# A change to a kernel

A Trainium2 kernel in raw Bass. Each change is traced through the code before it is run; then its result is given, and at the end why.

## The inputs

The reference program's inputs, by name, type and shape:

~~~text
x: float32 [4, 256, 256]
ctx_512: float32 [4, 256, 64]
g_xattn: float32 [1]
g_ffn: float32 [1]
L0_xattn_W_k: float32 [64, 64]
L0_xattn_b_k: float32 [64]
L0_xattn_ln_gamma: float32 [256]
L0_xattn_ln_beta: float32 [256]
L0_ffn_gate_w: float32 [256, 8]
L0_ffn_gate_b: float32 [8]
L0_ffn_w1: float32 [8, 256, 1024]
L0_ffn_b1: float32 [8, 1024]
L0_ffn_w2: float32 [8, 1024, 256]
L0_ffn_b2: float32 [8, 256]
~~~

## The kernel

This version passes the check below. Parts that the changes do not touch are left out, as marked.

~~~python
from contextlib import ExitStack
import numpy as np
import concourse.bass as bass
from concourse import mybir
ALU = mybir.AluOpType
ACT = mybir.ActivationFunctionType
F32 = mybir.dt.float32
F16 = mybir.dt.float16
BF16 = mybir.dt.bfloat16
I32 = mybir.dt.int32
U32 = mybir.dt.uint32
P = 128
X_SCALE = 2.0 ** 10
W_SCALE = 2.0 ** 10
H_SCALE = 2.0 ** 6
LN_EPS = 1e-5
SIM_EPS = 1e-6
def gated_block(nc, x, ctx_kv, g_xattn, g_ffn, w_k, b_k, ln_gamma, ln_beta,
                gate_w, gate_b, w1, b1, w2, b2, out):
    B, S, D = x.shape
    C = ctx_kv.shape[2]
    E, _, F = w1.shape
    N = B * S
    TT = N // P
    HB = S // P
    DC = D // P
    FC = F // P
    KTOP = 2
    JT = N // P
    MAXT = (KTOP * N + E * (P - 1)) // P
    PAD = P
    STG = 3
    CH = DC * F
    assert DC * F == FC * D and S == D and HB == 2 and DC == 2 and FC == 8 and E == 8
    xn_rows = nc.dram_tensor("xn_rows", (N + PAD, D), F32).ap()
    es = ExitStack()
    with es:
        def sb(name, shape, dt):
            return es.enter_context(nc.sbuf_tensor(name, shape, dt))
        def sem(name):
            return es.enter_context(nc.semaphore(name))
        bank = [es.enter_context(nc.psum_tensor(f"bank{i}", [P, 512], F32)) for i in range(8)]
# ... lines 43 to 47 left out
        ctx_sb = sb("ctx_sb", [P, TT, C], F32)
        shared = sb("shared", [P, N], F32)
        ctxT = shared[0:C + 1, :]
        atrow = shared[:, 0:N // 2].rearrange("p (t r) -> p t r", t=HB * KTOP)
        atcol = shared[:, N // 2:N].rearrange("p (t v c) -> p t v c", t=HB * KTOP, v=2)
        wk_sb = sb("wk_sb", [C, C], F32)
        wkT = sb("wkT", [C + 1, C], F32)
        kvT = sb("kvT", [C, N], F32)
# ... lines 56 to 66 left out
        b1_sb = sb("b1_sb", [P, E * FC], F32)
        gates = sb("gates", [P, 2], F32)
        gslot = sb("gslot", [P, 1], F32)
        ident = sb("ident", [P, P], F32)
        before = sb("before", [P, P], BF16)
# ... lines 72 to 93 left out
        mask = sb("mask", [P, TT, KTOP, E], F32)
# ... lines 95 to 102 left out
        rcf = sb("rcf", [P, TT, KTOP, 2], F32)
        tokm = sb("tokm", [P, TT], F32)
        entw = sb("entw", [P, TT, KTOP], F32)
        iota_r = sb("iota_r", [P, P], F32)
        iota_p = sb("iota_p", [P, 1], F32)
        padid = sb("padid", [P, E * JT], F32)
        ids = sb("ids", [P, E * JT], I32)
        wts = sb("wts", [P, E * JT], F32)
        cnti = sb("cnti", [1, E], I32)
        cntr = sb("cntr", [1, E], I32)
        ntile = sb("ntile", [1, E], I32)
        ntf = sb("ntf", [1, E], F32)
        zer8 = sb("zer8", [1, E], F32)
        cend = sb("cend", [1, E], F32)
        cendi = sb("cendi", [1, E], I32)
        giota = sb("giota", [1, MAXT + 2], F32)
        past = sb("past", [1, MAXT + 2, E], F32)
        pastn = sb("pastn", [1, MAXT + 2, E], F32)
        eg = sb("eg", [1, MAXT + 2], F32)
        sg = sb("sg", [1, MAXT + 2], F32)
        col1 = sb("col1", [1, MAXT + 2], F32)
        col2 = sb("col2", [1, MAXT + 2], F32)
        coli = sb("coli", [1, MAXT + 2], I32)
        egi = sb("egi", [1, MAXT + 2], I32)
        gidx = sb("gidx", [P, 1], I32)
        sidx = sb("sidx", [P, 1], I32)
        wcur = sb("wcur", [P, 1], F32)
# ... lines 130 to 137 left out
        ctx_in = sem("ctx_in")
# ... lines 139 to 141 left out
        consts = sem("consts")
        wk_t = sem("wk_t")
        wkT_ok = sem("wkT_ok")
        b1_t = sem("b1_t")
        b1_ok = sem("b1_ok")
        ctx_t = sem("ctx_t")
        ctxT_ok = sem("ctxT_ok")
        kv_mm = sem("kv_mm")
        kv_ok = sem("kv_ok")
        kvT_mm = sem("kvT_mm")
        kvT_ok = sem("kvT_ok")
        gate_in = sem("gate_in")
        ident_ok = sem("ident_ok")
        ones_row = sem("ones_row")
# ... lines 156 to 178 left out
        mask_ok = sem("mask_ok")
        rank_mm = sem("rank_mm")
        slot_ok = sem("slot_ok")
        place_ok = sem("place_ok")
        place_mm = sem("place_mm")
        comb_ok = sem("comb_ok")
        comb_t = sem("comb_t")
# ... lines 186 to 191 left out
        plan_ok = sem("plan_ok")
        meta_ok = sem("meta_ok")
# ... lines 194 to 205 left out
        added = sem("added")
        ysb_free = sem("ysb_free")
        NSMALL = 5
        NCONST = 6
        STEPS = B + 2
        NW = 2 * E
        PEEL = 3
        EARLY = 4
        def w_dram(n):
            e, which = divmod(n, 2)
            src = w2 if which else w1
            return src[e].rearrange("(c p) n -> p c n", p=P)
        def w_stage(n, lo=0, hi=CH):
            return stage[:, n % STG, lo:hi]
        block = es.enter_context(nc.Block())
        @block.sync
        def _(sp):
            sp.dma_start(xs[:, 0:HB, :], x[0].rearrange("(h p) d -> p h d", p=P)).then_inc(x_in[0], 16)
            for b in range(1, B):
                sp.dma_start(xs[:, HB * b:HB * b + HB, :],
                             x[b].rearrange("(h p) d -> p h d", p=P)).then_inc(x_in[b], 16)
            sp.dma_start(gw[:, :, :], gate_w.rearrange("(c p) e -> p c e", p=P)).then_inc(gate_in, 16)
            sp.dma_start(gb[:, :], gate_b.partition_broadcast(P)).then_inc(gate_in, 16)
            sp.dma_start(b2_sb[:, :], b2).then_inc(gate_in, 16)
            def load_weights(n):
                if n >= STG:
                    sp.wait_ge(hi_ok, 4 * (n - STG + 1))
                    sp.wait_ge(lo_ok, 4 * (n - STG + 1))
                c = DC if n % 2 == 0 else FC
                sp.dma_start(w_stage(n).rearrange("p (c n) -> p c n", c=c), w_dram(n)).then_inc(w_in[n % STG], 16)
            for n in range(STG):
                load_weights(n)
            sp.wait_ge(consts, NCONST)
            sp.dma_start(xn_rows[N:N + PAD, :], zeros[:, :]).then_inc(pads_out, 16)
            sp.dma_start(out[N:N + PAD, :], zeros[:, :]).then_inc(pads_out, 16)
            for n in range(STG, NW):
                load_weights(n)
        @block.scalar
        def _(act):
            nc.scalar.preload_act_table(ACT.Exp)
            act.dma_start(ctx_sb[:, :, :], ctx_kv.rearrange("b (h p) c -> p (b h) c", p=P)).then_inc(ctx_in, 16)
            act.dma_start(wk_sb[:, :], w_k).then_inc(ctx_in, 16)
            act.dma_start(wkT[C:C + 1, :], b_k.unsqueeze(0)).then_inc(ctx_in, 16)
            act.dma_start(gates[:, 0:1], g_xattn.partition_broadcast(P)).then_inc(small_in, 16)
            act.dma_start(gates[:, 1:2], g_ffn.partition_broadcast(P)).then_inc(small_in, 16)
            act.dma_start(neggamma[:, :], ln_gamma.partition_broadcast(P)).then_inc(small_in, 16)
            act.dma_start(negbeta[:, :], ln_beta.partition_broadcast(P)).then_inc(small_in, 16)
            act.dma_start(b1_rows[:, :], b1.rearrange("e (c p) -> (e c) p", p=P)).then_inc(small_in, 16)
            act.wait_ge(wk_t, 1)
            nc.scalar.copy(wkT[0:C, :], bank[7][0:C, 0:C]).then_inc(wkT_ok, 1)
            for i in range(2):
                act.wait_ge(ctx_t, i + 1)
                nc.scalar.copy(ctxT[0:C, i * 512:i * 512 + 512], bank[i][0:C, :]).then_inc(ctxT_ok, 1)
            def kvT_copy(i):
                act.wait_ge(kvT_mm, i + 1)
                nc.scalar.copy(kvT[:, i * 512:i * 512 + 512], bank[5 - 2 * i][0:C, :]).then_inc(kvT_ok, 1)
            def x2T_copy(b):
                act.wait_ge(x2_t, b + 1)
                if b >= 1:
                    act.wait_ge(lg_mm, b)
                nc.scalar.copy(x2T[:, :, :].rearrange("p c s -> p (c s)"), bank[3][:, :]).then_inc(x2T_ok, 1)
            def normalise(b):
                act.wait_ge(rstd2_ok, b + 1)
                for h in range(HB):
                    i = HB * b + h
                    nc.scalar.activation(sim[:, b % 2, h, :], bank[4 + h][:, 0:S], ACT.Identity,
                                         bias=nmr[:, i:i + 1], scale=rstd[:, 1, i:i + 1]).then_inc(simn_ok, 1)
            def outT_copy(b):
                act.wait_ge(out_mm, b + 1)
                if b >= 1:
                    act.wait_ge(sim_mm, b)
                nc.scalar.mul(outT[:, :], bank[2][0:C, 0:S], float(D) ** -0.5).then_inc(outT_ok, 1)
            def exponentials(b):
                for h in range(HB):
                    i = HB * b + h
                    act.wait_ge(aff_ok, i + 1)
                    nc.scalar.activation(sim[:, b % 2, h, :], sim[:, b % 2, h, :], ACT.Exp,
                                         bias=negmax[:, i:i + 1], scale=-1.0,
                                         accum_out=esum[:, i:i + 1]).then_inc(exp_ok, 1)
            def second_exp(b):
                t = slice(HB * b, HB * b + HB)
                act.wait_ge(dif_ok, b + 1)
                nc.scalar.activation(e2[:, t], dif[:, t], ACT.Exp).then_inc(e2_ok, 1)
            def combT_copy(b):
                act.wait_ge(comb_t, b + 1)
                if b >= 1:
                    act.wait_ge(b2_mm, b)
                nc.scalar.copy(combT[:, :], bank[1][0:E, 0:HB * P]).then_inc(combT_ok, 1)
            def pT_copy(b):
                act.wait_ge(p_t, b + 1)
                if b >= 1:
                    act.wait_ge(out_mm, b)
                nc.scalar.copy(pT[:, :, :].rearrange("p c s -> p (c s)"), bank[0][:, :]).then_inc(pT_ok, 1)
            def high_part(n, q):
                if q == 0:
                    act.wait_ge(w_in[n % STG], 16 * (n // STG + 1))
                r = slice(q * CH // 4, (q + 1) * CH // 4)
                nc.scalar.activation(whi[:, n // 2, n % 2, r], w_stage(n)[:, r], ACT.Copy,
                                     scale=W_SCALE).then_inc(hi_ok, 1)
            def high_half(n):
                for q in range(4):
                    high_part(n, q)
            def store_normed(b):
                act.wait_ge(xn2_ok, HB * (b + 1))
                act.dma_start(xn_rows[b * S:b * S + S, :].rearrange("(h p) d -> p h d", p=P),
                              xn[:, HB * b:HB * b + HB, :]).then_inc(rows_out, 16)
            def store_residual(b):
                act.wait_ge(res_ok, b + 1)
                act.dma_start(out[b * S:b * S + S, :].rearrange("(h p) d -> p h d", p=P),
                              xs[:, HB * b:HB * b + HB, :]).then_inc(res_out, 16)
            def kv_copy(i):
                act.wait_ge(kv_mm, i + 1)
                nc.scalar.copy(kv[:, i * 4:i * 4 + 4, :].rearrange("p t c -> p (t c)"),
                               bank[4 + 2 * i][:, 0:4 * C]).then_inc(kv_ok, 1)
            kv_copy(0)
            pT_copy(0)
            kvT_copy(0)
            outT_copy(0)
            act.wait_ge(small_in, 16 * NSMALL)
            nc.scalar.activation(gates[:, :], gates[:, :], ACT.Tanh).then_inc(tanh_ok, 1)
            pT_copy(1)
            kvT_copy(1)
            kv_copy(1)
            act.wait_ge(b1_t, 1)
            nc.scalar.copy(b1_sb[:, :], bank[7][:, 0:E * FC]).then_inc(b1_ok, 1)
            high_half(0)
            for s in range(STEPS):
                if 0 <= s - 2 < B:
# ... lines 334 to 343 left out
                if s + 2 < B:
                    pT_copy(s + 2)
                if s == 0:
                    high_half(1)
                if s == 1:
                    high_half(2)
                if s == B:
                    combT_copy(0)
# ... lines 352 to 355 left out
            for b in range(1, B):
                store_residual(b)
            act.wait_ge(b1_ok, 1)
            act.wait_ge(plan_ok, 1)
            act.wait_ge(rows_out, 16 * B)
            nc.scalar.preload_act_table(ACT.Gelu_apprx_tanh)
            tile = act.alloc_register("act_tile")
            act.reg_mov(tile, 0)
            def token_high(n):
                act.wait_ge(xg_t, n)
                nc.scalar.activation(xhi[:, :, :].rearrange("p c t -> p (c t)"), bank[5][:, 0:D], ACT.Copy,
                                     scale=X_SCALE).then_inc(xhi_ok, 1)
# ... lines 368 to 401 left out
        def _(pool):
            pg = nc.gpsimd
            steps = [0]
            def link(ins):
                steps[0] += 1
                ins.then_inc(pool_step, 1)
                pool.wait_ge(pool_step, steps[0])
# ... lines 409 to 412 left out
            def deviation(k, b):
                t = slice(HB * b, HB * b + HB)
                return pg.tensor_tensor(rstd[:, k, t], veps[:, k, t], halfneg[:, 0:HB], ALU.pow)
            def normed(k, b):
                link(deviation(k, b))
                for i in range(HB * b, HB * b + HB):
                    ins = pg.tensor_scalar(xn[:, i, :], xs[:, i, :], mneg[:, k, i:i + 1], rstd[:, k, i:i + 1],
                                           ALU.add, ALU.mult)
                    ins.then_inc(xn1_ok if k == 0 else xn2_ok, 1)
# ... lines 422 to 425 left out
            pg.affine_select(out=before[:, :], in_=ones[:, :], compare_op=ALU.is_gt, fill=0.0, base=0,
                             pattern=[[1, P]], channel_multiplier=-1).then_inc(consts, 1)
            pg.memset(zeros[:, :], 0.0).then_inc(consts, 1)
            pg.iota(iota_e[:, :], [[1, E]], base=0, channel_multiplier=0,
                    allow_small_or_imprecise_dtypes=True).then_inc(consts, 1)
            pg.iota(giota[:, :], [[1, MAXT + 2]], base=0, channel_multiplier=0,
                    allow_small_or_imprecise_dtypes=True).then_inc(consts, 1)
            pg.iota(iota_r[:, :], [[1, P]], base=0, channel_multiplier=0,
                    allow_small_or_imprecise_dtypes=True).then_inc(consts, 1)
            pg.iota(iota_p[:, :], [[0, 1]], base=0, channel_multiplier=1,
                    allow_small_or_imprecise_dtypes=True).then_inc(consts, 1)
            link(pg.iota(tokm[:, :], [[P, TT]], base=-N, channel_multiplier=1,
                         allow_small_or_imprecise_dtypes=True))
            def place(b):
                pool.wait_ge(slot_ok, b + 1)
                if b == 0:
                    pool.wait_ge(kvT_mm, 2)
                    pool.wait_ge(kv_mm, 2)
                else:
                    pool.wait_ge(place_mm, b)
                for h in range(HB):
                    i = HB * b + h
                    for k in range(KTOP):
                        t = h * KTOP + k
                        pg.tensor_scalar(atrow[:, t, :], iota_r[:, :], rcf[:, i, k, 0:1], None, ALU.is_equal)
                        pg.tensor_scalar(atcol[:, t, 0, :], iota_r[:, 0:E * JT], rcf[:, i, k, 1:2],
                                         tokm[:, i:i + 1], ALU.is_equal, ALU.mult)
                        pg.tensor_scalar(atcol[:, t, 1, :], iota_r[:, 0:E * JT], rcf[:, i, k, 1:2],
                                         entw[:, i, k:k + 1], ALU.is_equal, ALU.mult).then_inc(place_ok, 1)
            def token_weights(b):
                t = slice(HB * b, HB * b + HB)
                link(pg.tensor_tensor(wmask[:, t, :, :].rearrange("p h k e -> p (h k) e"),
                                      mask[:, t, :, :].rearrange("p h k e -> p (h k) e"),
                                      wk2[:, t, :].rearrange("p h k -> p (h k)").unsqueeze(2).broadcast_to(
                                          [P, HB * KTOP, E]), ALU.mult))
                pg.tensor_tensor(comb[:, t, :], wmask[:, t, 0, :], wmask[:, t, 1, :], ALU.add).then_inc(comb_ok, 1)
            for s in range(STEPS):
                if s < B:
                    t = slice(HB * s, HB * s + HB)
                    pool.wait_ge(mv2_ok, s + 1)
                    link(deviation(1, s))
                    pg.tensor_tensor(nmr[:, t], mneg[:, 1, t], rstd[:, 1, t], ALU.mult).then_inc(rstd2_ok, 1)
                if 0 <= s - 1 < B:
                    pool.wait_ge(mv3_ok, s)
                    pool.wait_ge(p_t, s)
                    normed(2, s - 1)
                if 0 <= s - 2 < B:
                    place(s - 2)
                    token_weights(s - 2)
            pool.wait_ge(pads_out, 32)
            pool.wait_ge(rows_out, 16 * B)
            pool.wait_ge(plan_ok, 1)
            pool.wait_ge(meta_ok, 1)
            total = pool.value_load(cendi[0:1, E - 1:E], min_val=16, max_val=MAXT)
            def gather(g, first=False):
                col = pool.value_load(coli[0:1, bass.ds(g, 1)], min_val=0, max_val=E * JT - 1)
                if not first:
                    pool.wait_ge(xg_t, g)
                pg.tensor_copy(gidx[:, :], ids[:, bass.ds(col, 1)]
                               ).then_inc(gidx_ok, 1)
                pool.wait_ge(gidx_ok, 1)
                pool.indirect_dma_start(
                    out=xg[:, :], out_offset=None, in_=xn_rows,
                    in_offset=bass.IndirectOffsetOnAxis(gidx[:, :].bitcast(U32), 0)).then_inc(xg_in, 16)
                pool.sem_clear(gidx_ok)
            def add_rows(g, first=False):
                col = pool.value_load(coli[0:1, bass.ds(g, 1)], min_val=0, max_val=E * JT - 1)
                if not first:
# ... lines 494 to 516 left out
        def _(dve):
            v = nc.vector
            steps = [0]
            def link(ins):
                steps[0] += 1
                ins.then_inc(dve_step, 1)
                dve.wait_ge(dve_step, steps[0])
            def mark(ins):
                steps[0] += 1
                ins.then_inc(dve_step, 1)
            v.memset(ctxT[C:C + 1, :], 1.0).then_inc(ones_row, 1)
            mark(v.memset(zer8[:, :], 0.0))
            def tiles(b):
                return range(HB * b, HB * b + HB)
            def aggregate(k, b, eps, ready):
                t = slice(HB * b, HB * b + HB)
                dve.wait_ge(dve_step, steps[0])
                for i in tiles(b):
                    mark(v.bn_aggr(mv[:, k, i, :], st[:, k, i, :]))
                dve.wait_ge(dve_step, steps[0])
                mark(v.tensor_scalar(mneg[:, k, t], mv[:, k, t, 0], -1.0, None, ALU.mult))
                v.tensor_scalar(veps[:, k, t], mv[:, k, t, 1], eps, None, ALU.add).then_inc(ready, 1)
            def input_stats(b):
                dve.wait_ge(x_in[b], 16)
                for i in tiles(b):
                    mark(v.bn_stats(st[:, 0, i, :], xs[:, i, :]))
                aggregate(0, b, LN_EPS, mv1_ok)
            def sim_stats(b):
                for h in range(HB):
                    dve.wait_ge(sim_mm, HB * b + h + 1)
                    mark(v.bn_stats(st[:, 1, HB * b + h, :], bank[4 + h][:, 0:S]))
                aggregate(1, b, SIM_EPS, mv2_ok)
            def affine(b):
                dve.wait_ge(simn_ok, HB * (b + 1))
                link(v.tensor_tensor(sim[:, b % 2, :, :], sim[:, b % 2, :, :],
                                     neggamma[:, :].unsqueeze(1).broadcast_to([P, HB, S]), ALU.mult))
                for h in range(HB):
                    i = HB * b + h
                    v.tensor_tensor_reduce(sim[:, b % 2, h, :], sim[:, b % 2, h, :], negbeta[:, :], 1.0, 3.0e38,
                                           ALU.add, ALU.min, negmax[:, i:i + 1]).then_inc(aff_ok, 1)
            def residual(b):
                t = slice(HB * b, HB * b + HB)
                dve.wait_ge(exp_ok, HB * (b + 1))
                link(v.reciprocal(rsum[:, t], esum[:, t]))
                link(v.tensor_scalar(coef[:, t], rsum[:, t], gates[:, 0:1], None, ALU.mult))
                for h in range(HB):
                    i = HB * b + h
                    mark(v.scalar_tensor_tensor(out=xs[:, i, :], in0=sim[:, b % 2, h, :], scalar=coef[:, i:i + 1],
                                                in1=xs[:, i, :], op0=ALU.mult, op1=ALU.add))
                dve.wait_ge(dve_step, steps[0])
                for i in tiles(b):
                    mark(v.bn_stats(st[:, 2, i, :], xs[:, i, :]))
                aggregate(2, b, LN_EPS, mv3_ok)
            def top_two(b):
                t = slice(HB * b, HB * b + HB)
                dve.wait_ge(lg_mm, b + 1)
                link(v.tensor_tensor(lg[:, t, :], bank[6][:, 0:HB * E].rearrange("p (h e) -> p h e", h=HB),
                                     gb[:, :].unsqueeze(1).broadcast_to([P, HB, E]), ALU.add))
                for i in tiles(b):
                    mark(v.max(mx[:, i, :], lg[:, i, :]))
                dve.wait_ge(dve_step, steps[0])
                v.tensor_tensor(dif[:, t], mx[:, t, 1], mx[:, t, 0], ALU.subtract).then_inc(dif_ok, 1)
                for i in tiles(b):
                    mark(v.max_index(ix[:, i, :], mx[:, i, :], lg[:, i, :]))
                dve.wait_ge(dve_step, steps[0])
                link(v.tensor_copy(ixf[:, t, :], ix[:, t, 0:KTOP]))
                link(v.tensor_tensor(mask[:, t, :, :].rearrange("p h k e -> p (h k) e"),
                                     iota_e[:, :].unsqueeze(1).broadcast_to([P, HB * KTOP, E]),
                                     ixf[:, t, :].rearrange("p h k -> p (h k)").unsqueeze(2).broadcast_to(
                                         [P, HB * KTOP, E]), ALU.is_equal))
                v.tensor_tensor(mcount[:, t, :], mask[:, t, 0, :], mask[:, t, 1, :], ALU.add).then_inc(mask_ok, 1)
            def weights(b):
                t = slice(HB * b, HB * b + HB)
                dve.wait_ge(e2_ok, b + 1)
                link(v.tensor_scalar(den[:, t], e2[:, t], 1.0, None, ALU.add))
                link(v.reciprocal(wk2[:, t, 0], den[:, t]))
                link(v.tensor_tensor(wk2[:, t, 1], e2[:, t], wk2[:, t, 0], ALU.mult))
                mark(v.tensor_scalar(entw[:, t, :], wk2[:, t, :], gslot[:, 0:1], None, ALU.mult))
            def slots(b):
                t = slice(HB * b, HB * b + HB)
                dve.wait_ge(rank_mm, b + 1)
                link(v.tensor_tensor(rmask[:, t, :, :],
                                     bank[6][:, 32:32 + HB * E].rearrange("p (h e) -> p h e", h=HB).unsqueeze(2).broadcast_to(
                                         [P, HB, KTOP, E]),
                                     mask[:, t, :, :], ALU.mult))
                with nc.allow_low_precision(reason="whole numbers below 1024"):
                    link(v.tensor_reduce(ranki[:, t, :], rmask[:, t, :, :], mybir.AxisListType.X, ALU.add))
                mark(v.tensor_scalar(rc[:, t, :, 0], ranki[:, t, :], P - 1, None, ALU.bitwise_and))
                link(v.tensor_scalar(rhigh[:, t, :], ranki[:, t, :], 7, None, ALU.logical_shift_right))
                link(v.scalar_tensor_tensor(out=rc[:, t, :, 1], in0=ix[:, t, 0:KTOP].bitcast(I32), scalar=3,
                                            in1=rhigh[:, t, :], op0=ALU.logical_shift_left, op1=ALU.bitwise_or))
                v.tensor_copy(rcf[:, t, :, :], rc[:, t, :, :]).then_inc(slot_ok, 1)
            def bias_out(b):
                t = slice(HB * b, HB * b + HB)
                dve.wait_ge(b2_mm, b + 1)
                v.scalar_tensor_tensor(out=xs[:, t, :].rearrange("p h d -> p (h d)"), in0=bank[1][:, :],
                                       scalar=gates[:, 1:2], in1=xs[:, t, :].rearrange("p h d -> p (h d)"),
                                       op0=ALU.mult, op1=ALU.add).then_inc(res_ok, 1)
            def low_part(n, q):
                if q == 0:
                    dve.wait_ge(w_in[n % STG], 16 * (n // STG + 1))
                r = slice(q * CH // 4, (q + 1) * CH // 4)
                dve.wait_ge(hi_ok, 4 * n + q + 1)
                v.scalar_tensor_tensor(out=wlo[:, n // 2, n % 2, r], in0=w_stage(n)[:, r], scalar=W_SCALE,
                                       in1=whi[:, n // 2, n % 2, r], op0=ALU.mult,
                                       op1=ALU.subtract).then_inc(lo_ok, 1)
            for b in range(B):
                input_stats(b)
# ... lines 625 to 627 left out
            def low_half(n):
                for q in range(4):
                    low_part(n, q)
            for s in range(STEPS):
# ... lines 632 to 638 left out
                    low_half(0)
                if s == STEPS - 1:
                    bias_out(0)
                    low_half(2)
                if 0 <= s - 2 < B:
                    top_two(s - 2)
                if 0 <= s - 1 < B:
                    residual(s - 1)
                if s == STEPS - 2:
                    low_half(1)
                if 0 <= s - 2 < B:
                    weights(s - 2)
                    slots(s - 2)
            link(v.tensor_copy(cnti[:, :], bank[6][0:1, 64:64 + E]))
            link(v.tensor_scalar(cntr[:, :], cnti[:, :], P - 1, None, ALU.add))
            link(v.tensor_scalar(ntile[:, :], cntr[:, :], 7, None, ALU.logical_shift_right))
            link(v.tensor_copy(ntf[:, :], ntile[:, :]))
            link(v.tensor_tensor_scan(cend[:, :], ntf[:, :], zer8[:, :], 0.0, ALU.add, ALU.add))
            mark(v.tensor_copy(cendi[:, :], cend[:, :]))
            link(v.tensor_tensor(past[:, :, :], cend[:, :].unsqueeze(1).broadcast_to([1, MAXT + 2, E]),
                                 giota[:, :].unsqueeze(2).broadcast_to([1, MAXT + 2, E]), ALU.is_le))
            mark(v.tensor_tensor(pastn[:, :, :], past[:, :, :], ntf[:, :].unsqueeze(1).broadcast_to([1, MAXT + 2, E]),
                                 ALU.mult))
            link(v.tensor_reduce(eg[:, :], past[:, :, :], mybir.AxisListType.X, ALU.add))
            mark(v.tensor_scalar(egi[:, :], eg[:, :], float(FC), None, ALU.mult))
            link(v.tensor_reduce(sg[:, :], pastn[:, :, :], mybir.AxisListType.X, ALU.add))
            link(v.tensor_tensor(col1[:, :], giota[:, :], sg[:, :], ALU.subtract))
            link(v.scalar_tensor_tensor(out=col2[:, :], in0=eg[:, :], scalar=float(JT), in1=col1[:, :],
                                        op0=ALU.mult, op1=ALU.add))
            v.tensor_scalar(coli[:, :], col2[:, :], float(E * JT - 1), None, ALU.min).then_inc(plan_ok, 1)
            dve.wait_ge(place_mm, B)
            link(v.tensor_scalar(padid[:, :], bank[7][:, 0:E * JT], 0.0, iota_p[:, 0:1], ALU.is_equal, ALU.mult))
            v.tensor_copy(wts[:, :], bank[7][:, E * JT:2 * E * JT])
            v.scalar_tensor_tensor(out=ids[:, :], in0=bank[7][:, 0:E * JT], scalar=float(N), in1=padid[:, :],
                                   op0=ALU.add, op1=ALU.add).then_inc(meta_ok, 1)
            def token_low(n):
                dve.wait_ge(xhi_ok, n)
                v.scalar_tensor_tensor(out=xlo[:, :, :].rearrange("p c t -> p (c t)"), in0=bank[5][:, 0:D],
                                       scalar=X_SCALE, in1=xhi[:, :, :].rearrange("p c t -> p (c t)"),
                                       op0=ALU.mult, op1=ALU.subtract).then_inc(xlo_ok, 1)
            def expert_tile(chunk):
                g = dve.snap(tile, min_val=0, max_val=MAXT - 1)
                for q in range(FC // 2):
                    f = slice(2 * q, 2 * q + 2)
                    dve.wait_ge(act_ok, g * FC + 2 * q + 2)
                    v.tensor_scalar(hhi[:, f, :], hact[:, f, :], H_SCALE, None, ALU.mult).then_inc(hhi_ok, 1)
                    dve.wait_ge(hhi_ok, g * 4 + q + 1)
                    v.scalar_tensor_tensor(out=hlo[:, f, :], in0=hact[:, f, :], scalar=H_SCALE,
                                           in1=hhi[:, f, :], op0=ALU.mult, op1=ALU.subtract).then_inc(hsplit_ok, 1)
                token_low(g + 2)
                if chunk is not None:
                    for q in range(4):
                        low_part(chunk, q)
                dve.reg_add(tile, tile, 1)
            for b in range(1, B):
                bias_out(b)
            low_half(EARLY - 1)
            tile = dve.alloc_register("dve_tile")
            dve.reg_mov(tile, 0)
            token_low(1)
# ... lines 699 to 714 left out
        def _(pe):
            pe.wait_ge(ident_ok, 1)
            pe.wait_ge(ctx_in, 48)
            pe.transpose(bank[7][0:C, 0:C], wk_sb[:, :], ident[0:C, 0:C]).then_inc(wk_t, 1)
            for i in range(TT):
                t = pe.transpose(bank[i // 4][0:C, i % 4 * P:i % 4 * P + P], ctx_sb[:, i, :], ident[:, :])
                if i % 4 == 3:
                    t.then_inc(ctx_t, 1)
            pe.wait_ge(wkT_ok, 1)
            pe.wait_ge(ones_row, 1)
            def keys(i):
                pe.wait_ge(ctxT_ok, i + 1)
                pe.matmul(bank[5 - 2 * i][0:C, :], wkT[:, :], ctxT[:, i * 512:i * 512 + 512],
                          start=True, stop=True).then_inc(kvT_mm, 1)
            def values(i):
                pe.wait_ge(ctxT_ok, i + 1)
                for t in range(4):
                    m = pe.matmul(bank[4 + 2 * i][:, t * C:t * C + C], ctxT[:, (4 * i + t) * P:(4 * i + t + 1) * P],
                                  wkT[:, :], start=True, stop=True)
                m.then_inc(kv_mm, 1)
            def transpose_p(b):
                pe.wait_ge(xn1_ok, HB * (b + 1))
                if b == 0:
                    pe.wait_ge(ctxT_ok, 1)
                else:
                    pe.wait_ge(pT_ok, b)
                for h in range(HB):
                    for c in range(DC):
                        t = pe.transpose(bank[0][:, c * S + h * P:c * S + h * P + P],
                                         xn[:, HB * b + h, c * P:c * P + P], ident[:, :])
                t.then_inc(p_t, 1)
            def attend(b):
                pe.wait_ge(pT_ok, b + 1)
                pe.wait_ge(kv_ok, 1 + b // 2)
                if b >= 1:
                    pe.wait_ge(outT_ok, b)
                for c in range(DC):
                    m = pe.matmul(bank[2][0:C, 0:S], kv[:, HB * b + c, :], pT[:, c, :],
                                  start=(c == 0), stop=(c == DC - 1))
                m.then_inc(out_mm, 1)
            def similarities(b):
                pe.wait_ge(outT_ok, b + 1)
                pe.wait_ge(kvT_ok, 1 + b // 2)
                if b >= 1:
                    pe.wait_ge(simn_ok, HB * b)
                for h in range(HB):
                    pe.matmul(bank[4 + h][:, 0:S], outT[:, h * P:h * P + P], kvT[:, b * S:b * S + S],
                              start=True, stop=True).then_inc(sim_mm, 1)
            def logits(b):
                pe.wait_ge(xn2_ok, HB * (b + 1))
                if b == 0:
                    pe.wait_ge(kvT_ok, 2)
                    pe.wait_ge(gate_in, 48)
                else:
                    pe.wait_ge(x2T_ok, b)
                for h in range(HB):
                    for c in range(DC):
                        t = pe.transpose(bank[3][:, c * S + h * P:c * S + h * P + P],
                                         xn[:, HB * b + h, c * P:c * P + P], ident[:, :])
                t.then_inc(x2_t, 1)
                pe.wait_ge(x2T_ok, b + 1)
                if b == 0:
                    pe.wait_ge(kv_ok, 2)
                else:
                    pe.wait_ge(slot_ok, b)
                for h in range(HB):
                    for c in range(DC):
                        m = pe.matmul(bank[6][:, h * E:h * E + E], x2T[:, c, h * P:h * P + P], gw[:, c, :],
                                      start=(c == 0), stop=(c == DC - 1))
                m.then_inc(lg_mm, 1)
            def ranks(b):
                pe.wait_ge(mask_ok, b + 1)
                if b == 0:
                    pe.wait_ge(consts, NCONST)
                for h in range(HB):
                    i = HB * b + h
                    o = bank[6][:, 32 + h * E:32 + h * E + E]
                    m = pe.matmul(o, before[:, :], mcount[:, i, :], start=True, stop=(i == 0))
                    for k in range(i):
                        m = pe.matmul(o, ones[:, :], mcount[:, k, :], start=False, stop=(k == i - 1))
                if b == B - 1:
                    for k in range(TT):
                        m = pe.matmul(bank[6][:, 64:64 + E], ones[:, :], mcount[:, k, :],
                                      start=(k == 0), stop=(k == TT - 1))
                m.then_inc(rank_mm, 1)
            def place(b):
                pe.wait_ge(place_ok, HB * KTOP * (b + 1))
                if b == 0:
                    pe.wait_ge(b1_ok, 1)
                for t in range(HB * KTOP):
                    m = pe.matmul(bank[7][:, 0:2 * E * JT], atrow[:, t, :], atcol[:, t, :, :],
                                  start=(b == 0 and t == 0), stop=(b == B - 1 and t == HB * KTOP - 1))
                m.then_inc(place_mm, 1)
            def bias_rows(b):
                pe.wait_ge(comb_ok, b + 1)
                pe.wait_ge(ctxT_ok, 2)
                if b >= 1:
                    pe.wait_ge(res_ok, b)
                for h in range(HB):
                    t = pe.transpose(bank[1][0:E, h * P:h * P + P], comb[:, HB * b + h, :], ident[:, :])
                t.then_inc(comb_t, 1)
                pe.wait_ge(combT_ok, b + 1)
                for h in range(HB):
                    m = pe.matmul(bank[1][:, h * D:h * D + D], combT[:, h * P:h * P + P], b2_sb[:, :],
                                  start=True, stop=True)
                m.then_inc(b2_mm, 1)
            values(0)
            transpose_p(0)
            keys(0)
            attend(0)
            keys(1)
            similarities(0)
            transpose_p(1)
            values(1)
            pe.wait_ge(small_in, 16 * NSMALL)
            pe.transpose(bank[7][:, 0:E * FC], b1_rows[:, :], ident[0:E * FC, 0:E * FC]).then_inc(b1_t, 1)
            attend(1)
            for s in range(STEPS):
                if 0 <= s - 2 < B:
                    logits(s - 2)
                if 0 <= s - 3 < B:
                    place(s - 3)
                if s == STEPS - 1:
                    bias_rows(1)
                if 0 <= s - 2 < B:
                    ranks(s - 2)
                if s == B:
                    bias_rows(0)
                if s + 1 < B:
                    similarities(s + 1)
                if s + 2 < B:
                    transpose_p(s + 2)
                    attend(s + 2)
            place(B - 1)
            for b in range(2, B):
                bias_rows(b)
            pe.wait_ge(plan_ok, 1)
            tile = pe.alloc_register("pe_tile")
            pe.reg_mov(tile, 0)
            def transpose_tokens(n):
                pe.wait_ge(xg_in, n * 16)
                for c in range(DC):
                    t = pe.transpose(bank[5][:, c * P:c * P + P], xg[:, c * P:c * P + P], ident[:, :])
                t.then_inc(xg_t, 1)
# ... lines 859 to 899 left out
_INS = ['x', 'ctx_512', 'g_xattn', 'g_ffn', 'L0_xattn_W_k', 'L0_xattn_b_k', 'L0_xattn_ln_gamma', 'L0_xattn_ln_beta',
        'L0_ffn_gate_w', 'L0_ffn_gate_b', 'L0_ffn_w1', 'L0_ffn_b1', 'L0_ffn_w2', 'L0_ffn_b2']
def kernel(**inputs):
# ... lines 903 to 908 left out
    for name in _INS:
        a = _np.ascontiguousarray(inputs[name])
        arrays[f"in_{name}"] = a
        args.append(nc.dram_tensor(f"in_{name}", a.shape, _mybir.dt.from_np(a.dtype), kind="ExternalInput").ap())
    B, S, D = inputs['x'].shape
    out = nc.dram_tensor("out_rows", (B * S + 128, D), _mybir.dt.float32, kind="ExternalOutput").ap()
# ... lines 915 to 918 left out
~~~

## The check

Each version is built for the chip and then run in the instruction-level simulator with its race detector on. The run must end, and the outputs must be finite and agree with the reference within bounds. A version can fail by a data race, a semaphore race, a deadlock, NaN or inf, wrong values, a read of memory that it has not written, or a refusal by the build. The simulator fills memory that was never written with NaN and refuses most reads of bytes that still belong to an earlier tile. The race detector takes semaphore waits and drains, with what follows from them, as order. Queue order serves between TensorE's matmuls and transposes, except in the row-tile case below; on another engine it does not order a compute instruction's write after an earlier compute instruction's read, whatever the distance. It also counts as data races, when nothing orders them, two engines on one PSUM bank and 32-partition quadrant, reads included; two matmuls from different row tiles of one tiling mode into one bank and quadrant; and two Pool instructions in which different Q7 cores both read or both write the same 16 partitions, the cores being counted from each operand's start partition. A wait on an engine's compute instruction covers its earlier compute instructions. Most reads of SBUF or PSUM bytes last written under another tensor's name are refused, padding included.

## Change 1, to the kernel above

~~~diff
--- before.py
+++ after.py
@@ -108,9 +108,9 @@
         padid = sb("padid", [P, E * JT], F32)
         ids = sb("ids", [P, E * JT], I32)
         wts = sb("wts", [P, E * JT], F32)
-        cnti = sb("cnti", [1, E], I32)
         cntr = sb("cntr", [1, E], I32)
         ntile = sb("ntile", [1, E], I32)
+        ngap = sb("ngap", [1, E], F32)
         ntf = sb("ntf", [1, E], F32)
         zer8 = sb("zer8", [1, E], F32)
         cend = sb("cend", [1, E], F32)
@@ -118,12 +118,9 @@
         giota = sb("giota", [1, MAXT + 2], F32)
         past = sb("past", [1, MAXT + 2, E], F32)
         pastn = sb("pastn", [1, MAXT + 2, E], F32)
-        eg = sb("eg", [1, MAXT + 2], F32)
         sg = sb("sg", [1, MAXT + 2], F32)
         col1 = sb("col1", [1, MAXT + 2], F32)
-        col2 = sb("col2", [1, MAXT + 2], F32)
         coli = sb("coli", [1, MAXT + 2], I32)
-        egi = sb("egi", [1, MAXT + 2], I32)
         gidx = sb("gidx", [P, 1], I32)
         sidx = sb("sidx", [P, 1], I32)
         wcur = sb("wcur", [P, 1], F32)
@@ -179,7 +176,8 @@
         mask_ok = sem("mask_ok")
         rank_mm = sem("rank_mm")
         slot_ok = sem("slot_ok")
-        place_ok = sem("place_ok")
+        atrow_ok = sem("atrow_ok")
+        atcol_ok = sem("atcol_ok")
         place_mm = sem("place_mm")
         comb_ok = sem("comb_ok")
         comb_t = sem("comb_t")
@@ -206,7 +204,8 @@
         added = sem("added")
         ysb_free = sem("ysb_free")
         NSMALL = 5
-        NCONST = 6
+        KEYS = [(0, S, 5), (S, S, 3), (2 * S, 2 * S, 1)]
+        NCONST = 7
         STEPS = B + 2
         NW = 2 * E
         PEEL = 3
@@ -243,9 +242,9 @@
         @block.scalar
         def _(act):
             nc.scalar.preload_act_table(ACT.Exp)
-            act.dma_start(ctx_sb[:, :, :], ctx_kv.rearrange("b (h p) c -> p (b h) c", p=P)).then_inc(ctx_in, 16)
             act.dma_start(wk_sb[:, :], w_k).then_inc(ctx_in, 16)
             act.dma_start(wkT[C:C + 1, :], b_k.unsqueeze(0)).then_inc(ctx_in, 16)
+            act.dma_start(ctx_sb[:, :, :], ctx_kv.rearrange("b (h p) c -> p (b h) c", p=P)).then_inc(ctx_in, 16)
             act.dma_start(gates[:, 0:1], g_xattn.partition_broadcast(P)).then_inc(small_in, 16)
             act.dma_start(gates[:, 1:2], g_ffn.partition_broadcast(P)).then_inc(small_in, 16)
             act.dma_start(neggamma[:, :], ln_gamma.partition_broadcast(P)).then_inc(small_in, 16)
@@ -253,12 +252,13 @@
             act.dma_start(b1_rows[:, :], b1.rearrange("e (c p) -> (e c) p", p=P)).then_inc(small_in, 16)
             act.wait_ge(wk_t, 1)
             nc.scalar.copy(wkT[0:C, :], bank[7][0:C, 0:C]).then_inc(wkT_ok, 1)
-            for i in range(2):
+            def ctxT_copy(i):
                 act.wait_ge(ctx_t, i + 1)
-                nc.scalar.copy(ctxT[0:C, i * 512:i * 512 + 512], bank[i][0:C, :]).then_inc(ctxT_ok, 1)
+                nc.scalar.copy(ctxT[0:C, i * 512:i * 512 + 512], bank[1 + 5 * i][0:C, :]).then_inc(ctxT_ok, 1)
             def kvT_copy(i):
                 act.wait_ge(kvT_mm, i + 1)
-                nc.scalar.copy(kvT[:, i * 512:i * 512 + 512], bank[5 - 2 * i][0:C, :]).then_inc(kvT_ok, 1)
+                at, n, o = KEYS[i]
+                nc.scalar.copy(kvT[:, at:at + n], bank[o][0:C, 0:n]).then_inc(kvT_ok, 1)
             def x2T_copy(b):
                 act.wait_ge(x2_t, b + 1)
                 if b >= 1:
@@ -317,17 +317,16 @@
                 act.wait_ge(kv_mm, i + 1)
                 nc.scalar.copy(kv[:, i * 4:i * 4 + 4, :].rearrange("p t c -> p (t c)"),
                                bank[4 + 2 * i][:, 0:4 * C]).then_inc(kv_ok, 1)
+            ctxT_copy(0)
+            pT_copy(0)
             kv_copy(0)
-            pT_copy(0)
             kvT_copy(0)
             outT_copy(0)
+            ctxT_copy(1)
             act.wait_ge(small_in, 16 * NSMALL)
             nc.scalar.activation(gates[:, :], gates[:, :], ACT.Tanh).then_inc(tanh_ok, 1)
             pT_copy(1)
             kvT_copy(1)
-            kv_copy(1)
-            act.wait_ge(b1_t, 1)
-            nc.scalar.copy(b1_sb[:, :], bank[7][:, 0:E * FC]).then_inc(b1_ok, 1)
             high_half(0)
             for s in range(STEPS):
                 if 0 <= s - 2 < B:
@@ -344,8 +343,13 @@
                 if s + 2 < B:
                     pT_copy(s + 2)
                 if s == 0:
+                    kvT_copy(2)
+                    kv_copy(1)
+                    act.wait_ge(b1_t, 1)
+                    nc.scalar.copy(b1_sb[:, :], bank[7][:, 0:E * FC]).then_inc(b1_ok, 1)
+                if s == 2:
                     high_half(1)
-                if s == 1:
+                if s == 3:
                     high_half(2)
                 if s == B:
                     combT_copy(0)
@@ -434,24 +438,19 @@
                     allow_small_or_imprecise_dtypes=True).then_inc(consts, 1)
             pg.iota(iota_p[:, :], [[0, 1]], base=0, channel_multiplier=1,
                     allow_small_or_imprecise_dtypes=True).then_inc(consts, 1)
-            link(pg.iota(tokm[:, :], [[P, TT]], base=-N, channel_multiplier=1,
-                         allow_small_or_imprecise_dtypes=True))
-            def place(b):
+            pg.iota(tokm[:, :], [[P, TT]], base=-N, channel_multiplier=1,
+                    allow_small_or_imprecise_dtypes=True).then_inc(consts, 1)
+            def place_rows(b):
                 pool.wait_ge(slot_ok, b + 1)
                 if b == 0:
-                    pool.wait_ge(kvT_mm, 2)
+                    pool.wait_ge(kvT_mm, 3)
                     pool.wait_ge(kv_mm, 2)
                 else:
                     pool.wait_ge(place_mm, b)
                 for h in range(HB):
-                    i = HB * b + h
                     for k in range(KTOP):
-                        t = h * KTOP + k
-                        pg.tensor_scalar(atrow[:, t, :], iota_r[:, :], rcf[:, i, k, 0:1], None, ALU.is_equal)
-                        pg.tensor_scalar(atcol[:, t, 0, :], iota_r[:, 0:E * JT], rcf[:, i, k, 1:2],
-                                         tokm[:, i:i + 1], ALU.is_equal, ALU.mult)
-                        pg.tensor_scalar(atcol[:, t, 1, :], iota_r[:, 0:E * JT], rcf[:, i, k, 1:2],
-                                         entw[:, i, k:k + 1], ALU.is_equal, ALU.mult).then_inc(place_ok, 1)
+                        pg.tensor_scalar(atrow[:, h * KTOP + k, :], iota_r[:, :], rcf[:, HB * b + h, k, 0:1], None,
+                                         ALU.is_equal).then_inc(atrow_ok, 1)
             def token_weights(b):
                 t = slice(HB * b, HB * b + HB)
                 link(pg.tensor_tensor(wmask[:, t, :, :].rearrange("p h k e -> p (h k) e"),
@@ -470,16 +469,18 @@
                     pool.wait_ge(p_t, s)
                     normed(2, s - 1)
                 if 0 <= s - 2 < B:
-                    place(s - 2)
+                    if s - 2 < B - 1:
+                        place_rows(s - 2)
                     token_weights(s - 2)
             pool.wait_ge(pads_out, 32)
             pool.wait_ge(rows_out, 16 * B)
             pool.wait_ge(plan_ok, 1)
-            pool.wait_ge(meta_ok, 1)
             total = pool.value_load(cendi[0:1, E - 1:E], min_val=16, max_val=MAXT)
             def gather(g, first=False):
                 col = pool.value_load(coli[0:1, bass.ds(g, 1)], min_val=0, max_val=E * JT - 1)
-                if not first:
+                if first:
+                    pool.wait_ge(meta_ok, 1)
+                else:
                     pool.wait_ge(xg_t, g)
                 pg.tensor_copy(gidx[:, :], ids[:, bass.ds(col, 1)]
                                ).then_inc(gidx_ok, 1)
@@ -606,6 +607,26 @@
                 link(v.scalar_tensor_tensor(out=rc[:, t, :, 1], in0=ix[:, t, 0:KTOP].bitcast(I32), scalar=3,
                                             in1=rhigh[:, t, :], op0=ALU.logical_shift_left, op1=ALU.bitwise_or))
                 v.tensor_copy(rcf[:, t, :, :], rc[:, t, :, :]).then_inc(slot_ok, 1)
+            def place_columns(b):
+                dve.wait_ge(slot_ok, b + 1)
+                if b == 0:
+                    dve.wait_ge(kvT_mm, 3)
+                    dve.wait_ge(kv_mm, 2)
+                else:
+                    dve.wait_ge(place_mm, b)
+                if b == B - 1:
+                    for h in range(HB):
+                        for k in range(KTOP):
+                            v.tensor_scalar(atrow[:, h * KTOP + k, :], iota_r[:, :], rcf[:, HB * b + h, k, 0:1],
+                                            None, ALU.is_equal).then_inc(atrow_ok, 1)
+                for h in range(HB):
+                    i = HB * b + h
+                    for k in range(KTOP):
+                        t = h * KTOP + k
+                        v.tensor_scalar(atcol[:, t, 0, :], iota_r[:, 0:E * JT], rcf[:, i, k, 1:2],
+                                        tokm[:, i:i + 1], ALU.is_equal, ALU.mult).then_inc(atcol_ok, 1)
+                        v.tensor_scalar(atcol[:, t, 1, :], iota_r[:, 0:E * JT], rcf[:, i, k, 1:2],
+                                        entw[:, i, k:k + 1], ALU.is_equal, ALU.mult).then_inc(atcol_ok, 1)
             def bias_out(b):
                 t = slice(HB * b, HB * b + HB)
                 dve.wait_ge(b2_mm, b + 1)
@@ -639,33 +660,30 @@
                     low_half(0)
                 if s == STEPS - 1:
                     bias_out(0)
-                    low_half(2)
+                    low_half(1)
                 if 0 <= s - 2 < B:
                     top_two(s - 2)
                 if 0 <= s - 1 < B:
                     residual(s - 1)
-                if s == STEPS - 2:
-                    low_half(1)
                 if 0 <= s - 2 < B:
                     weights(s - 2)
                     slots(s - 2)
-            link(v.tensor_copy(cnti[:, :], bank[6][0:1, 64:64 + E]))
-            link(v.tensor_scalar(cntr[:, :], cnti[:, :], P - 1, None, ALU.add))
+                    place_columns(s - 2)
+            bias_out(1)
+            link(v.tensor_scalar(cntr[:, :], bank[6][0:1, 64:64 + E], float(P - 1), None, ALU.add))
             link(v.tensor_scalar(ntile[:, :], cntr[:, :], 7, None, ALU.logical_shift_right))
             link(v.tensor_copy(ntf[:, :], ntile[:, :]))
+            mark(v.tensor_scalar(ngap[:, :], ntf[:, :], -1.0, float(JT), ALU.mult, ALU.add))
             link(v.tensor_tensor_scan(cend[:, :], ntf[:, :], zer8[:, :], 0.0, ALU.add, ALU.add))
             mark(v.tensor_copy(cendi[:, :], cend[:, :]))
             link(v.tensor_tensor(past[:, :, :], cend[:, :].unsqueeze(1).broadcast_to([1, MAXT + 2, E]),
                                  giota[:, :].unsqueeze(2).broadcast_to([1, MAXT + 2, E]), ALU.is_le))
-            mark(v.tensor_tensor(pastn[:, :, :], past[:, :, :], ntf[:, :].unsqueeze(1).broadcast_to([1, MAXT + 2, E]),
+            link(v.tensor_tensor(pastn[:, :, :], past[:, :, :], ngap[:, :].unsqueeze(1).broadcast_to([1, MAXT + 2, E]),
                                  ALU.mult))
-            link(v.tensor_reduce(eg[:, :], past[:, :, :], mybir.AxisListType.X, ALU.add))
-            mark(v.tensor_scalar(egi[:, :], eg[:, :], float(FC), None, ALU.mult))
             link(v.tensor_reduce(sg[:, :], pastn[:, :, :], mybir.AxisListType.X, ALU.add))
-            link(v.tensor_tensor(col1[:, :], giota[:, :], sg[:, :], ALU.subtract))
-            link(v.scalar_tensor_tensor(out=col2[:, :], in0=eg[:, :], scalar=float(JT), in1=col1[:, :],
-                                        op0=ALU.mult, op1=ALU.add))
-            v.tensor_scalar(coli[:, :], col2[:, :], float(E * JT - 1), None, ALU.min).then_inc(plan_ok, 1)
+            link(v.tensor_tensor(col1[:, :], giota[:, :], sg[:, :], ALU.add))
+            v.tensor_scalar(coli[:, :], col1[:, :], float(E * JT - 1), None, ALU.min).then_inc(plan_ok, 1)
+            bias_out(2)
             dve.wait_ge(place_mm, B)
             link(v.tensor_scalar(padid[:, :], bank[7][:, 0:E * JT], 0.0, iota_p[:, 0:1], ALU.is_equal, ALU.mult))
             v.tensor_copy(wts[:, :], bank[7][:, E * JT:2 * E * JT])
@@ -690,9 +708,9 @@
                     for q in range(4):
                         low_part(chunk, q)
                 dve.reg_add(tile, tile, 1)
-            for b in range(1, B):
-                bias_out(b)
-            low_half(EARLY - 1)
+            bias_out(3)
+            low_half(2)
+            low_half(3)
             tile = dve.alloc_register("dve_tile")
             dve.reg_mov(tile, 0)
             token_low(1)
@@ -716,15 +734,14 @@
             pe.wait_ge(ident_ok, 1)
             pe.wait_ge(ctx_in, 48)
             pe.transpose(bank[7][0:C, 0:C], wk_sb[:, :], ident[0:C, 0:C]).then_inc(wk_t, 1)
-            for i in range(TT):
-                t = pe.transpose(bank[i // 4][0:C, i % 4 * P:i % 4 * P + P], ctx_sb[:, i, :], ident[:, :])
-                if i % 4 == 3:
-                    t.then_inc(ctx_t, 1)
-            pe.wait_ge(wkT_ok, 1)
-            pe.wait_ge(ones_row, 1)
+            def context(i):
+                for t in range(4):
+                    m = pe.transpose(bank[1 + 5 * i][0:C, t * P:t * P + P], ctx_sb[:, 4 * i + t, :], ident[:, :])
+                m.then_inc(ctx_t, 1)
             def keys(i):
-                pe.wait_ge(ctxT_ok, i + 1)
-                pe.matmul(bank[5 - 2 * i][0:C, :], wkT[:, :], ctxT[:, i * 512:i * 512 + 512],
+                at, n, o = KEYS[i]
+                pe.wait_ge(ctxT_ok, 1 + i // 2)
+                pe.matmul(bank[o][0:C, 0:n], wkT[:, :], ctxT[:, at:at + n],
                           start=True, stop=True).then_inc(kvT_mm, 1)
             def values(i):
                 pe.wait_ge(ctxT_ok, i + 1)
@@ -734,9 +751,7 @@
                 m.then_inc(kv_mm, 1)
             def transpose_p(b):
                 pe.wait_ge(xn1_ok, HB * (b + 1))
-                if b == 0:
-                    pe.wait_ge(ctxT_ok, 1)
-                else:
+                if b >= 1:
                     pe.wait_ge(pT_ok, b)
                 for h in range(HB):
                     for c in range(DC):
@@ -754,7 +769,7 @@
                 m.then_inc(out_mm, 1)
             def similarities(b):
                 pe.wait_ge(outT_ok, b + 1)
-                pe.wait_ge(kvT_ok, 1 + b // 2)
+                pe.wait_ge(kvT_ok, min(b, 2) + 1)
                 if b >= 1:
                     pe.wait_ge(simn_ok, HB * b)
                 for h in range(HB):
@@ -798,7 +813,8 @@
                                       start=(k == 0), stop=(k == TT - 1))
                 m.then_inc(rank_mm, 1)
             def place(b):
-                pe.wait_ge(place_ok, HB * KTOP * (b + 1))
+                pe.wait_ge(atrow_ok, HB * KTOP * (b + 1))
+                pe.wait_ge(atcol_ok, 2 * HB * KTOP * (b + 1))
                 if b == 0:
                     pe.wait_ge(b1_ok, 1)
                 for t in range(HB * KTOP):
@@ -807,7 +823,6 @@
                 m.then_inc(place_mm, 1)
             def bias_rows(b):
                 pe.wait_ge(comb_ok, b + 1)
-                pe.wait_ge(ctxT_ok, 2)
                 if b >= 1:
                     pe.wait_ge(res_ok, b)
                 for h in range(HB):
@@ -818,26 +833,32 @@
                     m = pe.matmul(bank[1][:, h * D:h * D + D], combT[:, h * P:h * P + P], b2_sb[:, :],
                                   start=True, stop=True)
                 m.then_inc(b2_mm, 1)
+            context(0)
+            transpose_p(0)
+            pe.wait_ge(wkT_ok, 1)
+            pe.wait_ge(ones_row, 1)
             values(0)
-            transpose_p(0)
             keys(0)
             attend(0)
-            keys(1)
+            context(1)
             similarities(0)
             transpose_p(1)
+            keys(1)
+            attend(1)
+            keys(2)
             values(1)
             pe.wait_ge(small_in, 16 * NSMALL)
             pe.transpose(bank[7][:, 0:E * FC], b1_rows[:, :], ident[0:E * FC, 0:E * FC]).then_inc(b1_t, 1)
-            attend(1)
             for s in range(STEPS):
                 if 0 <= s - 2 < B:
                     logits(s - 2)
                 if 0 <= s - 3 < B:
                     place(s - 3)
+                if 0 <= s - 2 < B:
+                    ranks(s - 2)
                 if s == STEPS - 1:
                     bias_rows(1)
-                if 0 <= s - 2 < B:
-                    ranks(s - 2)
+                    bias_rows(2)
                 if s == B:
                     bias_rows(0)
                 if s + 1 < B:
@@ -846,8 +867,7 @@
                     transpose_p(s + 2)
                     attend(s + 2)
             place(B - 1)
-            for b in range(2, B):
-                bias_rows(b)
+            bias_rows(B - 1)
             pe.wait_ge(plan_ok, 1)
             tile = pe.alloc_register("pe_tile")
             pe.reg_mov(tile, 0)
~~~

### Trace

1. Hunks in diff order.
- Buffers: `cnti`, `eg`, `col2`, `egi` go; `ngap` [1, E] F32 comes.
- Semaphores: `place_ok` becomes `atrow_ok` and `atcol_ok`. `KEYS` is new and `NCONST` goes from 6 to 7.
- ScalarE: `ctx_sb` load order. `ctxT_copy(i)` reads banks 1 and 6. `kvT_copy` follows `KEYS` (banks 5, 3, 1). `kvT_copy(2)`, `kv_copy(1)` and the `b1_sb` copy move to s == 0; `high_half(1)` and `high_half(2)` move to s == 2 and 3.
- Pool: `tokm` loses `link` and increments `consts`. `place` becomes `place_rows`, called for s-2 < B-1 only. The `meta_ok` wait moves into `gather(first)`.
- VectorE: `place_columns` writes `atcol`, and `atrow` for b = B-1. The plan arithmetic uses `ngap`. `bias_out` and `low_half` move.
- TensorE: `context`, `keys`, `transpose_p`, `similarities`, `place`, `bias_rows` waits and call order.

2. Sizes: `bias_out(3)` is the last one, so B = 4, S = 256, HB = 2, TT = JT = 8, E = 8, STEPS = 6. SBUF shrinks apart from 32 bytes for `ngap`, so no space sum is needed.

3. Deleted names. `eg`, `col2` and `cnti` have no other printed use. `egi` may be used in lines left out; this cannot be judged.

4. Constants. Printed increments: `before`, `zeros`, `iota_e`, `giota`, `iota_r`, `iota_p`, `tokm`, seven in all. That equals `NCONST = 7`.

5. Prologue banks on TensorE.
- `context(0)` fills bank 1; `transpose_p(0)` fills bank 0, which now has no earlier user, so the dropped `ctxT_ok` wait is not missed.
- `values(0)` fills bank 4 and `keys(0)` fills bank 5 [0:256]. `similarities(0)` reuses banks 4 and 5. It waits `outT_ok` 1, and `outT_copy(0)` comes after `kv_copy(0)` and `kvT_copy(0)` on ScalarE, so both reads are covered.
- `context(1)` fills bank 6; `values(1)` overwrites it after `ctxT_ok` 2, which is the read of bank 6.
- `keys(1)` fills bank 3; `logits(0)` waits `kvT_ok` 2, the read of bank 3.
- `keys(2)` fills bank 1 after `ctxT_ok` 2. `bias_rows(0)` lost `pe.wait_ge(ctxT_ok, 2)`; does bank 1 remain guarded? `similarities(2)`, earlier in TensorE order, waits `min(2, 2) + 1 = 3` on `kvT_ok`, so `kvT_copy(2)` is done.

6. Prologue progress.
- TensorE at s = 0 waits `kvT_ok` 2 in `similarities(1)`; `kvT_copy(1)` precedes the ScalarE loop.
- `attend(2)` waits `pT_ok` 3 and `kv_ok` 2. ScalarE runs `pT_copy(2)`, `kvT_copy(2)`, `kv_copy(1)`, and the needed `p_t` 3, `kvT_mm` 3 and `kv_mm` 2 are all issued before `attend(2)`. No cycle in the printed lines.

7. `shared` aliasing. `atrow` and `atcol` overwrite `ctxT`. Both `place_rows(0)` and `place_columns(0)` wait `kvT_mm` 3 and `kv_mm` 2, the last reads of `ctxT`. ScalarE's writes precede those matmuls by `ctxT_ok`, and the ones row by `ones_row`.

8. VectorE reading Pool's `iota_r` and `tokm` without a `consts` wait: is there an order? `slots(0)` waits `rank_mm` 1, and TensorE's `ranks(0)` waits `consts` 7, so yes, transitively. The same chain, through `slot_ok`, gives Pool its own `iota_r` in `place_rows(0)` although the `link` on `tokm` went.

9. `atrow_ok` has two incrementing engines. Pool gives 4 per b for b = 0, 1, 2, making 12. VectorE gives 4 for b = 3 after `dve.wait_ge(place_mm, b)` at 3, and `place(2)` waited for 12 first. No increment can stand in for another, and VectorE's overwrite of `atrow` follows the reads of `place(2)`. `atcol_ok`: 8 per b, 32 at the end, matching `2 * HB * KTOP * (b + 1)`.

10. Removed block and its waits, on Pool. The old `place(b)` began with `pool.wait_ge(slot_ok, b + 1)` for every b, 0 to 3, and ran directly before `token_weights(b)`. The latter reads `mask[:, t]` and `wk2[:, t]`, VectorE's output of `top_two(b)` and `weights(b)`, and its printed body contains no wait before those reads. What orders it now?
- s = 2: `place_rows(0)` waits `slot_ok` 1; `slots(0)` follows `weights(0)` with links, so `mask` and `wk2` are ready.
- s = 4: `place_rows(2)` waits `slot_ok` 3. Ready likewise.
- s = 5: `s < B` is false, `s - 1 = 4 < B` is false, so no `mv2_ok`, `mv3_ok` or `p_t` wait. `if s - 2 < B - 1` is 3 < 3, false, so `place_rows(3)` and its `slot_ok` 4 wait are skipped. `token_weights(3)` then issues `pg.tensor_tensor(wmask[...], mask[:, 6:8], wk2[:, 6:8])` at once.
The last waits Pool passed are those of step 4: `mv3_ok` 4, `p_t` 4, `slot_ok` 3, `place_mm` 2, and the `link`s inside `normed(2, 3)` and `token_weights(2)`, waits on Pool itself.

11. Could an earlier wait imply the b = 3 data? `mv3_ok` 4 comes from `residual(3)` at VectorE step 4. `top_two(3)` is at VectorE step 5 and waits `lg_mm` 4, hence `x2_t` 4, which itself needs `xn2_ok` 8 from Pool's `normed(2, 3)` at step 4. So `mask[:, 6:8]` and `wk2[:, 6:8]` are written well after `slot_ok` 3, behind `bias_out(0)` and `low_half(1)`. Nothing releases Pool from them: reader and writer are unordered, and Pool is likely to read first, finding never-written bytes. The big-picture page of the Trainium skill says engines run in parallel and synchronise only through semaphores.

12. Remaining places, briefly.
- Plan: `sg` sums past·(8 − ntile), and g + sg equals the old 8·eg + g − Σ ntile; the clamp is 63. `ngap` is marked before a later `link`, and `pastn` is linked before `sg`.
- The `cntr` read of bank 6 follows `rank_mm` 4. The PSUM page allows VectorE to read fp32 there, and the output is in SBUF.
- Tail: `bias_rows(2)` waits `res_ok` 2 from `bias_out(1)`, which follows `place_columns(3)`, needing `slot_ok` 4 and `place_mm` 3. `bias_rows(3)` waits `res_ok` 3 from `bias_out(2)`, which precedes the `place_mm` 4 wait. No cycle shows; the `combT_copy` calls after the first are left out.
- `gather(first)` takes `meta_ok` before reading `ids`, and `wts` was copied before that increment.

13. Forecast. The one fault found is certain in structure: on Pool at s = 5, `mask[:, 6:8]` and `wk2[:, 6:8]` are read with no wait after `top_two(3)` and `weights(3)`. The same read may also meet unwritten NaN, which could carry through `comb` into `out`. The unordered pair exists on every schedule, so a data race is expected to be reported first, with an unwritten read or NaN as the alternatives.

Verdict before the run: it fails with a data race (chance of passing: 4 in 100).

### Result

The version read memory that it had not written, or went out of bounds.

~~~text
RuntimeError: Attempt to read data for sbuf tensor mask (id: 54) accessed memory that's uninitialized
~~~

## Trying a fix

Steps 10 and 11 found this fault: the message's `mask` is the tensor that `token_weights(3)` reads on Pool once `place_rows(3)` is skipped. A repair can supply `slot_ok` 4 there; putting the wait inside `token_weights` serves every b.

~~~diff
--- before.py
+++ after.py
@@ -453,4 +453,5 @@
                                          ALU.is_equal).then_inc(atrow_ok, 1)
             def token_weights(b):
+                pool.wait_ge(slot_ok, b + 1)
                 t = slice(HB * b, HB * b + HB)
                 link(pg.tensor_tensor(wmask[:, t, :, :].rearrange("p h k e -> p (h k) e"),
~~~

`slot_ok` 4 comes after `top_two(3)` and `weights(3)` on VectorE, so `mask` and `wk2` are complete before Pool reads them. For smaller b the wait repeats a count already passed. `slots(3)` needs only `rank_mm` 4, issued before `bias_rows(3)` waits `comb_ok` 4, so no cycle appears. The remaining risk is a second fault hidden by the first, most likely around the left-out `combT_copy` calls; it weighs little. Chance of passing: 90 in 100.

The patched version passed the check.

The run confirms that the missing order on Pool was the fault, and the check reports no second one behind it; the patched version was not run on a chip. The patch cures the fault and gives up only an overlap of `token_weights(3)` with `slots(3)`. "`slots(3)` needs only `rank_mm` 4" holds for its body; `slot_ok` 4 also stands behind `e2_ok` 4 in `weights(3)`, raised by `second_exp`, whose call is left out.

## Why change 1 failed

The rule that decides the case is that order between engines comes only from semaphores; it is from the Trainium skill's big-picture page, and the missing wait is from the code. Before the change, `pool.wait_ge(slot_ok, b + 1)` in `place(b)`, run for every b, protected `token_weights(b)`.

A chip would be harmed as well (not run): Pool could combine stale SBUF bytes into `comb`, which feeds `bias_rows(3)`.

The trace in hindsight. Steps 10 and 11 found the cause; step 13 chose the wrong report. It said "a data race is expected to be reported first, with an unwritten read or NaN as the alternatives", assuming that an unordered pair is reported before an unwritten read. Nothing printed gives the detector that precedence. Step 11 itself held the better answer: Pool is "likely to read first, finding never-written bytes". The check refuses such a read, and `mask[:, 6:8]` has no printed writer before `top_two(3)`. NaN as an alternative is weaker still, since the refused read comes before any value spreads.

Step 12's "No cycle shows" agrees with the patched version, which keeps those lines and passes. The other counts hold on recounting: 7 `consts`, 12 + 4 `atrow_ok`, 32 `atcol_ok`.

To carry over. When work moves to another engine and a helper call becomes conditional, list the waits inside that helper and check which later reads on the old engine relied on them in the skipped trip. If the reader then runs before the first write of its SBUF bytes, expect the unwritten read to be reported.
